# A change to a kernel

A Trainium2 kernel in raw Bass. Each change is traced through the code before it is run; then its result is given, and at the end why.

## The inputs

From the reference program:

~~~python
kernel_name = 'mk_xattn_ffn_d1_seqx_r4_750c02'
~~~

The reference program's inputs, by name, type and shape:

~~~text
x: float32 [16, 128, 512]
ctx_2048: float32 [16, 128, 512]
L0_xattn_w_in: float32 [384, 128]
L0_xattn_b_in: float32 [384]
L0_xattn_w_out: float32 [128, 128]
L0_xattn_b_out: float32 [128]
L0_xattn_w_ct: float32 [128, 128]
L0_xattn_b_ct: float32 [128]
L0_ffn_Wr: float32 [16, 512]
L0_ffn_bias: float32 [16]
L0_ffn_Wg: float32 [16, 512, 256]
L0_ffn_Wu: float32 [16, 512, 256]
L0_ffn_Wd: float32 [16, 256, 512]
L0_ffn_sWg: float32 [512, 256]
L0_ffn_sWu: float32 [512, 256]
L0_ffn_sWd: float32 [256, 512]
~~~

## The kernel

This version passes the check below. Parts that the changes do not touch are left out, as marked.

~~~python
from contextlib import ExitStack
import concourse.bass as bass
from concourse import mybir
F32 = mybir.dt.float32
BF16 = mybir.dt.bfloat16
I32 = mybir.dt.int32
ALU = mybir.AluOpType
ACT = mybir.ActivationFunctionType
AX = mybir.AxisListType
P = 128
SEQS, T = 16, 512
HEADS, D = 8, 16
LOCAL = 64
QB = T // P
EPS = 1e-5
EXPERTS, INNER = 16, 256
TOKENS = SEQS * P
BLOCKS = 2 * TOKENS // P + EXPERTS - 1
Q_PARTS = (0, 0, 1, 0, 1, 2)
K_PARTS = (0, 1, 0, 2, 1, 0)
STACK = 6 * D
UNITS = 2 * QB
MASKED = -1e38
C_ID, C_IOTA, C_REV, C_TILE, C_ONE, C_ROW1, C_SPARE, C_HALF, C_END = 0, 128, 256, 272, 304, 320, 321, 322, 323
B_ID, B_MASK, B_TRI, B_ONES, B_SEL, B_ZERO, B_END = 0, 128, 384, 512, 640, 896, 1152
W_Q, W_K, W_V, W_O, W_CT, W_R, W_BIAS, W_END = 0, 128, 256, 384, 640, 768, 832, 840
BQ, BK, BV0, BV1, BO, BCT, BR = range(W_BIAS, W_BIAS + 7)
TABLE = 5 * BLOCKS
class Turn:
    def __init__(self, first, trip, step):
        self.first, self.trip, self.step = first, trip, step
        self.n = first if isinstance(trip, int) and trip == 0 else trip * step + first
        self.buf = first % step
        self.round = trip + first // step
    def plus(self, d):
        return Turn(self.first + d, self.trip, self.step)
def after(eng, sem, count):
    if isinstance(count, int) and count <= 0:
        return
    eng.wait_ge(sem, count)
def window(block):
    lo, hi = max(0, P * block - LOCAL), min(T, P * block + P + LOCAL)
    return lo, hi - lo, lo - (P * block - LOCAL)
def xattn_moe_kernel(nc, x, ctx_in, const_f, const_b, w_small, w_gu, w_d, sw_gu, sw_d, out):
    es = ExitStack()
    with es:
        def sb(name, shape, dt=F32):
            return es.enter_context(nc.sbuf_tensor(name, shape, dt))
        def sem(name):
            return es.enter_context(nc.semaphore(name))
        xn_rows = nc.dram_tensor("xn_rows", (TOKENS, T), F32).ap()
        out_rows = out.rearrange("a p t -> (a p) t")
        wgu = sb("wgu", [P, EXPERTS * 4 * 512])
        X = sb("X", [P, SEQS, T])
# ... lines 55 to 64 left out
        y_out = sb("y_out", [P, 2, T])
# ... lines 66 to 81 left out
        kstack = [over([HEADS, T], BF16) for _ in range(3)]
        vaug = [over([QB, HEADS, 32]) for _ in range(3)]
        enc = [over([T]) for _ in range(3)]
        xn1 = over([T])
        qparts = over([3, T], BF16)
        kparts = over([3, T], BF16)
        qres = over([T])
        kres = over([T])
# ... lines 90 to 106 left out
        wsm = over([W_END])
# ... lines 108 to 136 left out
        before = wd_flat[:, 0:BLOCKS * EXPERTS].rearrange("p (b e) -> p b e", b=BLOCKS)
        table = wd_flat[:, 1500:1500 + TABLE]
        hot_block = wd_flat[:, 1750:1750 + 4 * BLOCKS].bitcast(BF16).rearrange("p (q b) -> p q b", q=8)
        bank = [es.enter_context(nc.psum_tensor(f"bank{i}", [P, 512], F32)) for i in range(8)]
        s1, s2, oacc, misc = bank[0:2], bank[2:4], bank[4:6], bank[6:8]
# ... lines 142 to 149 left out
        wd_in = [sem(f"wd_in{i}") for i in range(2)]
        y_stored = [sem(f"y_stored{i}") for i in range(2)]
        gathered = [sem(f"gathered{i}") for i in range(2)]
        added = [sem(f"added{i}") for i in range(2)]
        spare_stored = sem("spare_stored")
        setup = sem("setup")
        beff_mm, beff_ready = sem("beff_mm"), sem("beff_ready")
        stats1, mom1, eps1, rstd1, xn1_ready = (sem(s) for s in ("stats1", "mom1", "eps1", "rstd1", "xn1_ready"))
        stats2, mom2, eps2, rstd2, xn2_ready = (sem(s) for s in ("stats2", "mom2", "eps2", "rstd2", "xn2_ready"))
        q_mm, k_mm, v_mm = sem("q_mm"), sem("k_mm"), sem("v_mm")
        q_p1, q_res, q_p2, q_p3 = sem("q_p1"), sem("q_res"), sem("q_p2"), sem("q_p3")
        k_p1, k_res, k_p2, k_p3 = sem("k_p1"), sem("k_res"), sem("k_p2"), sem("k_p3")
        v_ready = sem("v_ready")
        s1_ready, rowmax = sem("s1_ready"), sem("rowmax")
        m_step, m_mm, m_rows = sem("m_step"), sem("m_mm"), sem("m_rows")
        s2_ready, exp_ready, pv_done = sem("s2_ready"), sem("exp_ready"), sem("pv_done")
        o_copied = [sem(f"o_copied{i}") for i in range(2)]
        dens_in = [sem(f"dens_in{i}") for i in range(3)]
        recips_in = [sem(f"recips_in{i}") for i in range(3)]
        den_mm, recip_step, o_ready = sem("den_mm"), sem("recip_step"), sem("o_ready")
        cut_ready = sem("cut_ready")
        proj_mm, relu_ready, gated_ready = sem("proj_mm"), sem("relu_ready"), sem("gated_ready")
# ... lines 172 to 184 left out
        def mask(blk):
            lo, w, off = window(blk)
            return cb[:, B_MASK + off:B_MASK + off + w]
        STACK_DMAS = 12 * 16
        DVE, PE, POOL, SP = (sem(f"passed_{e}") for e in ("dve", "pe", "pool", "sp"))
        def stand(eng, own, sem, count):
            after(eng, sem, count)
            if not isinstance(count, int):
                eng.sem_inc(own, 1)
        def attention_steps(eng, step):
            for i in range(-2, 4):
                step(Turn(i, 0, 3))
            with eng.Fori(0, 3) as trip:
                for k in range(3):
                    step(Turn(4 + k, trip, 3))
            for i in range(13, 19):
                step(Turn(i, 0, 3))
        def rowmax_unit(i, u):
            e = i if u < UNITS - 2 else i.plus(1)
            return (e, (u + 2) % UNITS) if has(e, 0) else None
        def has(i, d):
            return not isinstance(i.n, int) or 0 <= i.n + d < SEQS
        block = es.enter_context(nc.Block())
        @block.sync
        def _(sp):
            sp.dma_start(wsm, w_small).then_inc(weights_in, 16)
            sp.dma_start(X[:, 0, :], x[0]).then_inc(x_in[0], 16)
            sp.dma_start(cf[:], const_f).then_inc(consts_in, 16)
# ... lines 213 to 216 left out
            sp.dma_start(swd[:], sw_d).then_inc(shared_in, 16)
            def send(stack, parts, groups, sem):
                for g in groups:
                    which = (Q_PARTS if stack is qstack else K_PARTS)[g]
                    sp.dma_start(stack[sem[1]][D * g:D * g + D, :, :], parts[:, which, :]).then_inc(sem[0], 16)
            def step(i):
                d = i.plus(1)
                def denominators(g):
                    c = i.plus(-2)
                    sp.wait_ge(o_copied[g], c.n + 1)
                    sp.dma_start(dens[64 * g:64 * g + 64, :], ounorm[g][D:P:32, :]).then_inc(dens_in[c.buf], 16)
                c = i.plus(-2)
                if has(i, -2):
                    denominators(0)
                if has(i, 1):
                    stand(sp, SP, s2_ready, 2 * UNITS * (i.n - 1))
                    to = (stack_in[d.buf], d.buf)
                    sp.wait_ge(q_p1, d.n + 1)
                    send(qstack, qparts, (0, 1, 3), to)
                if has(i, -2):
                    denominators(1)
                if has(i, 1):
                    sp.wait_ge(q_p2, d.n + 1)
                    send(qstack, qparts, (2, 4), to)
                    sp.wait_ge(q_p3, d.n + 1)
                    send(qstack, qparts, (5,), to)
                if has(i, -2):
                    sp.wait_ge(recip_step, 5 * (c.n + 1))
                    for p in range(3):
                        sp.dma_start(recip_rows[HEADS * p:HEADS * p + HEADS, :],
                                     recip_parts[:, p, :]).then_inc(recips_in[c.buf], 16)
                if has(i, 1):
                    sp.wait_ge(k_p1, d.n + 1)
                    send(kstack, kparts, (0, 2, 5), to)
                    sp.wait_ge(k_p2, d.n + 1)
                    send(kstack, kparts, (1, 4), to)
                    sp.wait_ge(k_p3, d.n + 1)
                    send(kstack, kparts, (3,), to)
                if has(i, -3):
                    e = i.plus(-3)
                    sp.wait_ge(xn2_ready, e.n + 1)
                    sp.dma_start(xn_rows[bass.ds(e.n * P, P), :], xn2).then_inc(xn_stored[e.buf], 16)
                if has(i, 0):
                    after(sp, gated_ready, i.n - 2)
                    sp.dma_start(enc[i.buf], ctx_in[bass.ds(i.n, 1), :, :].rearrange("a p t -> (a p) t")
                                 ).then_inc(enc_in[i.buf], 16)
                    sp.wait_ge(m_rows, i.n + 1)
                    sp.dma_start(qstack[i.buf][STACK:STACK + 3, :, :], mrows[0:96, :]).then_inc(max_in[i.buf], 16)
            attention_steps(sp, step)
            sp.wait_ge(l_ready, SEQS)
# ... lines 267 to 272 left out
            def load_wd(k):
                stand(sp, SP, dn_mm, k.n - 1)
                e = sp.value_load(expert_i[0:1, bass.ds(k.n - SEQS, 1)], min_val=0, max_val=EXPERTS - 1)
                sp.dma_start(wd[:, k.buf, :, :].rearrange("p c n -> p (c n)"),
                             w_d[bass.ds(e, 1), :, :].rearrange("a p n -> (a p) n")).then_inc(wd_in[k.buf], 16)
# ... lines 278 to 282 left out
        def _(pool):
            pool.wait_ge(consts_in, 32)
            def inverse_deviation(which, n, mom, eps, out_sem):
                stand(pool, POOL, mom, n + 1)
                nc.gpsimd.tensor_scalar(epsd[:, which:which + 1], moments[:, which, 1:2], EPS, None,
                                        ALU.add).then_inc(eps, 1)
                pool.wait_ge(eps, n + 1)
                nc.gpsimd.tensor_tensor(rstd[:, which:which + 1], epsd[:, which:which + 1],
                                        cf[:, C_HALF:C_HALF + 1], ALU.pow).then_inc(out_sem, 1)
            def third_part(n, res, to, p2_sem, p3_sem):
                stand(pool, POOL, p2_sem, n + 1)
                nc.gpsimd.tensor_tensor(to[:, 2, :], res, to[:, 1, :], ALU.subtract).then_inc(p3_sem, 1)
            def split_reciprocals(c):
                v = nc.gpsimd
                pool.wait_ge(recip_step, 5 * c.n + 1)
                v.tensor_copy(recip_parts[:, 0, :], recips).then_inc(recip_step, 1)
                pool.wait_ge(recip_step, 5 * c.n + 2)
                v.tensor_tensor(recip_res, recips, recip_parts[:, 0, :], ALU.subtract).then_inc(recip_step, 1)
                pool.wait_ge(recip_step, 5 * c.n + 3)
                v.tensor_copy(recip_parts[:, 1, :], recip_res).then_inc(recip_step, 1)
                pool.wait_ge(recip_step, 5 * c.n + 4)
                v.tensor_tensor(recip_parts[:, 2, :], recip_res, recip_parts[:, 1, :],
                                ALU.subtract).then_inc(recip_step, 1)
            def split_max(a):
                v = nc.gpsimd
                neg = negmax.rearrange("p a b -> p (a b)")
                stand(pool, POOL, m_mm, a.n)
                pool.wait_ge(rowmax, 2 * UNITS * (a.n + 1))
                v.tensor_copy(mparts[:, 0, :], neg).then_inc(m_step, 1)
                pool.wait_ge(m_step, 4 * a.n + 1)
                v.tensor_tensor(mres, neg, mparts[:, 0, :], ALU.subtract).then_inc(m_step, 1)
                pool.wait_ge(m_step, 4 * a.n + 2)
                v.tensor_copy(mparts[:, 1, :], mres).then_inc(m_step, 1)
                pool.wait_ge(m_step, 4 * a.n + 3)
                v.tensor_tensor(mparts[:, 2, :], mres, mparts[:, 1, :], ALU.subtract).then_inc(m_step, 1)
            def cut_band(b, u):
                blk = u // 2
                _, w, off = window(blk)
                stand(pool, POOL, exp_ready, 2 * UNITS * b.n + 2 * u + 2)
                before, behind = probs[u % 4][:, :, 0:P - off], probs[u % 4][:, :, P - off:w]
                nc.gpsimd.affine_select(out=before, in_=before, compare_op=ALU.is_ge, fill=0.0, base=off,
                                        pattern=[[0, 4], [1, P - off]], channel_multiplier=-1)
                nc.gpsimd.affine_select(out=behind, in_=behind, compare_op=ALU.is_ge, fill=0.0, base=0,
                                        pattern=[[0, 4], [-1, w - P + off]],
                                        channel_multiplier=1).then_inc(cut_ready, 1)
            def step(i):
                for u in range(UNITS):
                    if u == 3 and has(i, 1):
                        third_part(i.n + 1, kres, kparts, k_p2, k_p3)
                    if has(i, -1):
                        cut_band(i.plus(-1), u)
                    if u == 1 and has(i, 1):
                        third_part(i.n + 1, qres, qparts, q_p2, q_p3)
                    if u == 1 and has(i, -3):
                        inverse_deviation(1, i.n - 3, mom2, eps2, rstd2)
                    if u == 2 and has(i, -2):
                        split_reciprocals(i.plus(-2))
                    if u == 4 and has(i, 2):
                        inverse_deviation(0, i.n + 2, mom1, eps1, rstd1)
                    if u == 5 and has(i, 0):
                        split_max(i)
            attention_steps(pool, step)
            pool.wait_ge(tables_ready, 1)
            def gather(k):
                stand(pool, POOL, gathered[k.buf], 16 * (k.round - SEQS // 2))
                nc.gpsimd.tensor_copy(gather_now[:, k.buf:k.buf + 1],
                                      gather_i[:, bass.ds(k.n - SEQS, 1)]).then_inc(gather_set, 1)
                pool.wait_ge(gather_set, k.n - SEQS + 1)
                stand(pool, POOL, t_mm, k.n - 1)
                nc.gpsimd.indirect_dma_start(
                    rows[:, k.buf, :], None, xn_rows[:, :],
                    bass.IndirectOffsetOnAxis(ap=gather_now[:, k.buf:k.buf + 1], axis=0),
                    bounds_check=TOKENS - 1, oob_is_err=True).then_inc(gathered[k.buf], 16)
            def add_rows(k):
                for b in range(2):
                    stand(pool, POOL, added[b], 16 * ((k.round if b or not k.buf else k.round + 1) - SEQS // 2))
                nc.gpsimd.tensor_copy(scatter_now[:, k.buf:k.buf + 1],
                                      scatter_i[:, bass.ds(k.n - SEQS, 1)]).then_inc(scatter_set, 1)
                stand(pool, POOL, scatter_set, k.n - SEQS + 1)
                stand(pool, POOL, y_ready, k.n + 1)
                nc.gpsimd.indirect_dma_start(
                    out_rows[:, :], bass.IndirectOffsetOnAxis(ap=scatter_now[:, k.buf:k.buf + 1], axis=0),
                    y_out[:, k.buf, :], None, bounds_check=TOKENS + P - 1, oob_is_err=True,
                    compute_op=ALU.add).then_inc(added[k.buf], 16)
            AHEAD = 4
            for k in range(AHEAD):
                gather(Turn(SEQS + k, 0, 2))
            pool.wait_ge(spare_stored, 16)
            for b in range(2):
                pool.wait_ge(y_stored[b], 16 * (SEQS // 2))
            for k in range(2):
                add_rows(Turn(SEQS + k, 0, 2))
# ... lines 375 to 383 left out
            for b in range(2):
                pool.wait_ge(added[b], 16 * len(range(b, BLOCKS, 2)))
        @block.tensor
        def _(pe):
            mm = nc.tensor.matmul
            pe.wait_ge(weights_in, 16)
            for g in range(2):
                last = mm(misc[0][:, 0:1], wsm[:, W_O + P * g:W_O + P * g + P], wsm[:, BV0 + g:BV0 + g + 1],
                          start=(g == 0), stop=(g == 1))
            last.then_inc(beff_mm, 1)
            pe.wait_ge(consts_in, 32)
            pe.wait_ge(setup, 7)
            def step(i):
                b, c, d, e = i.plus(-1), i.plus(-2), i.plus(1), i.plus(-3)
                for u in range(UNITS):
                    if rowmax_unit(i, u):
                        a, au = rowmax_unit(i, u)
                        blk, hg = au // 2, au % 2
                        lo, w, _ = window(blk)
                        if au == 0:
                            pe.wait_ge(stack_in[a.buf], STACK_DMAS * (a.round + 1))
                        for half in range(2):
                            r = 2 * UNITS * a.n + 2 * au + half
                            after(pe, rowmax, r - 1)
                            for j in range(2):
                                h = 4 * hg + 2 * half + j
                                o = s1[half][:, 256 * j:256 * j + w]
                                mm(o, qstack[a.buf][0:STACK, h, P * blk:P * blk + P],
                                   kstack[a.buf][0:STACK, h, lo:lo + w], start=True, stop=False)
                                last = mm(o, identb, mask(blk), start=False, stop=True)
                            last.then_inc(s1_ready, 1)
                    if has(i, -1):
                        blk, hg = u // 2, u % 2
                        lo, w, _ = window(blk)
                        if u == 0:
                            pe.wait_ge(max_in[b.buf], 16 * (b.round + 1))
                        for half in range(2):
                            r = 2 * UNITS * b.n + 2 * u + half
                            after(pe, exp_ready, r - 1)
                            for j in range(2):
                                h = 4 * hg + 2 * half + j
                                o = s2[half][:, 256 * j:256 * j + w]
                                last = mm(o, kstack[b.buf][0:STACK + 3, h, P * blk:P * blk + P],
                                          qstack[b.buf][0:STACK + 3, h, lo:lo + w], start=True, stop=True)
                            last.then_inc(s2_ready, 1)
                    if u < 2 and has(i, -2):
                        attend_values(c, UNITS - 2 + u)
                    if u >= 2 and has(i, -1):
                        attend_values(b, u - 2)
                    between(i, u)
            def between(i, u):
                a, b, c, d, e = i, i.plus(-1), i.plus(-2), i.plus(1), i.plus(-3)
                if u == 0 and has(i, 1):
                    pe.wait_ge(xn1_ready, d.n + 1)
                    after(pe, k_res, d.n)
                    after(pe, m_rows, d.n - 1)
                    after(pe, l_ready, d.n - 4)
                    mm(misc[1][:], wsm[:, W_Q:W_Q + P], xn1, start=True, stop=True).then_inc(q_mm, 1)
                if u == 1 and has(i, 1):
                    after(pe, v_ready, d.n)
                    after(pe, x2_ready, d.n - 3)
                    if isinstance(d.n, int) and d.n == 0:
                        pe.wait_ge(beff_ready, 1)
                    for k in range(QB):
                        last = mm(misc[0][:, P * k:P * k + P], xn1[:, P * k:P * k + P], wsm[:, W_V:W_V + P],
                                  start=True, stop=True)
                    last.then_inc(v_mm, 1)
                if u == 2 and has(i, 1):
                    pe.wait_ge(q_res, d.n + 1)
                    mm(misc[1][:], wsm[:, W_K:W_K + P], xn1, start=True, stop=True).then_inc(k_mm, 1)
                if u == 3 and has(i, -3):
                    pe.wait_ge(xn2_ready, e.n + 1)
                    if has(i, 1):
                        pe.wait_ge(k_res, d.n + 1)
                    after(pe, l_ready, e.n)
                    for k in range(4):
                        last = nc.tensor.transpose(misc[1][:, P * k:P * k + P], xn2[:, P * k:P * k + P], ident)
                    last.then_inc(xt_mm, 1)
                if u == 4 and has(i, -3):
# ... lines 463 to 470 left out
                if u == 5 and has(i, -2):
# ... lines 472 to 474 left out
                    elif has(i, 1):
                        pe.wait_ge(v_ready, d.n + 1)
                        pe.wait_ge(k_res, d.n + 1)
                    for g in range(2):
                        mm(misc[g][:], cb[0:3 * HEADS, B_SEL + P * g:B_SEL + P * g + P], recip_rows[0:3 * HEADS, :],
                           start=True, stop=True).then_inc(den_mm, 1)
                if u == 6 and has(i, -2):
                    pe.wait_ge(o_ready, 2 * c.n + 2)
                    for g in range(2):
                        last = mm(misc[0][:], wsm[:, W_O + P * g:W_O + P * g + P], onorm[g],
                                  start=(g == 0), stop=(g == 1))
                    last.then_inc(proj_mm, 1)
                if u == 6 and has(i, 0):
                    if not has(i, -2) and has(i, 1):
                        pe.wait_ge(k_res, d.n + 1)
                    pe.wait_ge(m_step, 4 * (a.n + 1))
                    nc.tensor.transpose(misc[1][:].bitcast(BF16)[0:96, 0:P],
                                        mparts.rearrange("p a b -> p (a b)"), identb).then_inc(m_mm, 1)
                if u == 7 and has(i, -3):
                    if has(i, 0):
                        pe.wait_ge(m_rows, a.n + 1)
                    stand(pe, PE, lt_ready, e.n + 1)
                    nc.tensor.transpose(misc[1][:, 0:EXPERTS], logitT[0:EXPERTS, :],
                                        cf[0:EXPERTS, C_ID:C_ID + EXPERTS]).then_inc(l_mm, 1)
                if u == 7 and has(i, -2):
                    pe.wait_ge(gated_ready, c.n + 1)
                    mm(misc[0][:], wsm[:, W_CT:W_CT + P], gated, start=True, stop=True).then_inc(ct_mm, 1)
            def attend_values(b, u):
                blk, hg = u // 2, u % 2
                lo, w, _ = window(blk)
                pe.wait_ge(cut_ready, UNITS * b.n + u + 1)
                if u == 0:
                    pe.wait_ge(v_ready, b.n + 1)
# ... lines 508 to 517 left out
            def turn_rows(k, shared):
                if shared:
                    pe.wait_ge(rows_in[k.buf], 16 * (k.round + 1))
                else:
                    pe.wait_ge(gathered[k.buf], 16 * (k.round - SEQS // 2 + 1))
                after(pe, t_ready, k.n - 1)
                for c in range(4):
                    last = nc.tensor.transpose(tb[k.buf][:, P * c:P * c + P], rows[:, k.buf, P * c:P * c + P], ident)
                last.then_inc(t_mm, 1)
            def gate_up(k, shared, between=None):
                pe.wait_ge(t_ready, k.n + 1)
                after(pe, act_ready, k.n - 1)
                if not shared:
                    e = pe.value_load(expert_i[0:1, bass.ds(k.n - SEQS, 1)], min_val=0, max_val=EXPERTS - 1)
                for c in range(4):
                    w = swgu[:, c, :] if shared else wgu[:, bass.ds(e * 2048 + 512 * c, 512)]
                    last = mm(gb[k.buf][:], rowsT[:, k.buf, c, :], w, start=(c == 0), stop=(c == 3))
                    if c == 2 and between:
                        turn_act(between)
                last.then_inc(gu_mm, 1)
            def turn_act(k):
                pe.wait_ge(act_ready, k.n + 1)
                after(pe, at_ready, k.n - 1)
                for c in range(2):
                    o = INNER * k.buf + P * c
                    last = nc.tensor.transpose(ab[:, o:o + P], act_in[:, k.buf, P * c:P * c + P], ident)
                last.then_inc(at_mm, 1)
            def down(k, shared):
                pe.wait_ge(at_ready, k.n + 1)
                after(pe, y_ready, k.n - 1)
                if not shared:
                    pe.wait_ge(wd_in[k.buf], 16 * (k.round - SEQS // 2 + 1))
                for c in range(2):
                    w = swd[:, c, :] if shared else wd[:, k.buf, c, :]
                    last = mm(yb[k.buf][:], actT[:, k.buf, c, :], w, start=(c == 0), stop=(c == 1))
                last.then_inc(dn_mm, 1)
# ... lines 554 to 571 left out
            def chunk(trip):
                pe.wait_ge(hot_ready, trip + 1)
                for q in range(8):
                    last = mm(rb[:, 0:TABLE], hot_row[:, q, :], hot_col[:, q, :, :].rearrange("p g b -> p (g b)"),
                              start=False, stop=False)
                last.then_inc(table_mm, 1)
            def tables():
                mm(rb[:, 0:TABLE], cb[:, B_ONES:B_ONES + P], cb[:, B_ZERO:B_ZERO + TABLE], start=False,
                   stop=True).then_inc(table_mm, 1)
            pe.wait_ge(shared_in, 32)
            turn_rows(Turn(0, 0, 2), True)
            def pe_step(k, shared):
                if not shared and k.first == SEQS:
                    pe.wait_ge(experts_in, 16 * EXPERTS)
                prev = k.plus(-1)
                prev_shared = shared or (k.first == SEQS and isinstance(k.trip, int))
                gate_up(k, shared, prev)
                if not (isinstance(k.n, int) and k.n == SEQS + BLOCKS - 1):
                    turn_rows(k.plus(1), shared and not (isinstance(k.n, int) and k.n == SEQS - 1))
                down(prev, prev_shared)
# ... lines 592 to 613 left out
        def _(act):
            act.wait_ge(weights_in, 16)
            act.wait_ge(beff_mm, 1)
            nc.scalar.activation(beff, misc[0][:, 0:1], ACT.Identity, bias=wsm[:, BO:BO + 1]).then_inc(beff_ready, 1)
            act.wait_ge(beff_ready, 1)
            def copy_out(c, hg):
                act.wait_ge(pv_done, UNITS * c.n + UNITS - 1 + hg)
                after(act, o_ready, 2 * c.n)
                nc.scalar.copy(ounorm[hg], oacc[hg][:]).then_inc(o_copied[hg], 1)
            def step(i):
                b, c, d, e = i.plus(-1), i.plus(-2), i.plus(1), i.plus(-3)
                for u in range(UNITS):
                    if has(i, -1):
                        blk = u // 2
                        _, w, _ = window(blk)
                        after(act, pv_done, UNITS * b.n + u - 3)
                        for half in range(2):
                            act.wait_ge(s2_ready, 2 * UNITS * b.n + 2 * u + half + 1)
                            nc.scalar.activation(
                                probs[u % 4][:, 2 * half:2 * half + 2, 0:w],
                                s2[half][:].rearrange("p (j c) -> p j c", j=2)[:, :, 0:w],
                                ACT.Exp, scale=D ** -0.5).then_inc(exp_ready, 1)
                    if u < 2 and has(i, -2):
                        copy_out(c, u)
                    if u == 0 and has(i, 1):
                        act.wait_ge(q_mm, d.n + 1)
                        first_part_free(d)
                        nc.scalar.activation(qparts[:, 0, :], misc[1][:], ACT.Identity,
                                             bias=wsm[:, BQ:BQ + 1]).then_inc(q_p1, 1)
                    if u == 1 and has(i, 1):
                        act.wait_ge(q_res, d.n + 1)
                        nc.scalar.copy(qparts[:, 1, :], qres).then_inc(q_p2, 1)
                        act.wait_ge(v_mm, d.n + 1)
                        nc.scalar.copy(vaug[d.buf][:, :, :, 0:D].rearrange("p b h d -> p (b h) d"),
                                       misc[0][:].rearrange("p (g d) -> p g d", d=D)).then_inc(v_ready, 1)
                    if u == 2 and has(i, 1):
                        act.wait_ge(k_mm, d.n + 1)
                        nc.scalar.activation(kparts[:, 0, :], misc[1][:], ACT.Identity,
                                             bias=wsm[:, BK:BK + 1]).then_inc(k_p1, 1)
                    if u == 3 and has(i, 1):
                        act.wait_ge(k_res, d.n + 1)
                        nc.scalar.copy(kparts[:, 1, :], kres).then_inc(k_p2, 1)
                    if u == 3 and has(i, -3):
                        act.wait_ge(xt_mm, e.n + 1)
                        nc.scalar.copy(xn2T.rearrange("p a b -> p (a b)"), misc[1][:]).then_inc(xt_ready, 1)
                    if u == 4 and has(i, -3):
                        act.wait_ge(router_mm, e.n + 1)
                        nc.scalar.activation(logitT[0:EXPERTS, :], misc[0][0:EXPERTS, 0:P], ACT.Identity,
                                             bias=wsm[0:EXPERTS, BR:BR + 1]).then_inc(lt_ready, 1)
                    if u == 6 and has(i, -2):
                        act.wait_ge(proj_mm, c.n + 1)
                        after(act, gated_ready, c.n)
                        nc.scalar.activation(relu_o, misc[0][:], ACT.Relu, bias=beff).then_inc(relu_ready, 1)
            def first_part_free(d):
                prev = d.plus(-1)
                if not isinstance(d.n, int) or d.n >= 1:
                    act.wait_ge(stack_in[prev.buf], STACK_DMAS * (prev.round + 1))
            attention_steps(act, step)
            tb, gb, ab = bank[0:2], bank[2:4], bank[4]
            act.wait_ge(setup, 8)
            act.dma_start(out_rows[TOKENS:TOKENS + P, :], y_out[:, 1, :]).then_inc(spare_stored, 16)
            for b in range(3):
                act.wait_ge(xn_stored[b], 16 * len(range(b, SEQS, 3)))
            def load_rows(k):
                after(act, t_mm, k.n - 1)
                act.dma_start(rows[:, k.buf, :], xn_rows[bass.ds(k.n * P, P), :]).then_inc(rows_in[k.buf], 16)
            def rows_copy(k):
                act.wait_ge(t_mm, k.n + 1)
                after(act, gu_mm, k.n - 1)
                nc.scalar.copy(rowsT[:, k.buf, :, :].rearrange("p a b -> p (a b)"), tb[k.buf][:]).then_inc(t_ready, 1)
            def act_copy(k):
                act.wait_ge(at_mm, k.n + 1)
                after(act, dn_mm, k.n - 1)
                nc.scalar.copy(actT[:, k.buf, :, :].rearrange("p a b -> p (a b)"),
                               ab[:, INNER * k.buf:INNER * k.buf + INNER]).then_inc(at_ready, 1)
            def silu(k):
                act.wait_ge(gu_mm, k.n + 1)
                after(act, at_mm, k.n - 1)
                nc.scalar.activation(act_in[:, k.buf, :], gb[k.buf][:, 0:INNER], ACT.Silu).then_inc(silu_ready, 1)
            def store_shared(k):
                act.wait_ge(y_ready, k.n + 1)
                act.dma_start(out_rows[bass.ds(k.n * P, P), :], y_out[:, k.buf, :]).then_inc(y_stored[k.buf], 16)
            load_rows(Turn(0, 0, 2))
            load_rows(Turn(1, 0, 2))
# ... lines 698 to 700 left out
            def step_experts(k, load, store):
                act_copy(k.plus(-1))
                rows_copy(k.plus(1))
                if load:
                    load_rows(k.plus(2))
                silu(k)
                if store:
                    store_shared(k.plus(-1))
# ... lines 709 to 723 left out
            last = Turn(SEQS + BLOCKS - 1, 0, 2)
            act_copy(last.plus(-1))
            silu(last)
            act_copy(last)
        @block.vector
        def _(dve):
            v = nc.vector
            for b in range(3):
                v.memset(kstack[b][STACK:STACK + 3, :, :], 1.0).then_inc(setup, 1)
                v.memset(vaug[b][:, :, :, D:2 * D], 1.0).then_inc(setup, 1)
            dve.wait_ge(consts_in, 32)
            v.tensor_copy(cb[:], cb_f).then_inc(setup, 1)
            v.memset(y_out[:, 1, :], 0.0).then_inc(setup, 1)
            dve.wait_ge(weights_in, 16)
            def normalise(which, n, src, dst, rstd_sem, ready):
                dve.wait_ge(rstd_sem, n + 1)
                v.tensor_scalar(dst, src, moments[:, which, 0:1], rstd[:, which:which + 1],
                                ALU.subtract, ALU.mult).then_inc(ready, 1)
            def moments_of(which, n, src, st, mom, before):
                stand(dve, DVE, before, n)
                v.bn_stats(stats[:, which, :], src).then_inc(st, 1)
                stand(dve, DVE, st, n + 1)
                v.bn_aggr(moments[:, which, :], stats[:, which, :]).then_inc(mom, 1)
            def seq(n):
                return X[:, bass.ds(n, 1), :].rearrange("p a t -> p (a t)")
            def maximum(s, su, half):
                blk, hg = su // 2, su % 2
                _, w, _ = window(blk)
                h = 4 * hg + 2 * half
                dve.wait_ge(s1_ready, 2 * UNITS * s.n + 2 * su + half + 1)
                v.tensor_reduce(negmax[:, h:h + 2, blk:blk + 1],
                                s1[half][:].rearrange("p (j c) -> p j c", j=2)[:, :, 0:w],
                                AX.X, ALU.max, negate=True).then_inc(rowmax, 1)
            def reciprocals(c):
                dve.wait_ge(dens_in[c.buf], 32 * (c.round + 1))
                if not isinstance(c.n, int) or c.n >= 1:
                    prev = c.plus(-1)
                    stand(dve, DVE, recips_in[prev.buf], 48 * (prev.round + 1))
                v.reciprocal(recips, dens).then_inc(recip_step, 1)
            def step(i):
                a, c, d, e, f = i, i.plus(-2), i.plus(1), i.plus(-3), i.plus(2)
                for u in range(UNITS):
                    if u == 0 and has(i, -3):
                        dve.wait_ge(ct_mm, e.n + 1)
                        v.scalar_tensor_tensor(seq(e.n), misc[0][:], wsm[:, BCT:BCT + 1], seq(e.n),
                                               ALU.add, ALU.add).then_inc(x2_ready, 1)
                    if u == UNITS - 2 and has(i, 0):
                        dve.wait_ge(m_step, 4 * a.n + 2)
                    if rowmax_unit(i, u):
                        maximum(*rowmax_unit(i, u), 0)
                    if u == 7 and has(i, -2):
                        dve.wait_ge(relu_ready, c.n + 1)
                        dve.wait_ge(enc_in[c.buf], 16 * (c.round + 1))
                        v.tensor_tensor(gated, relu_o, enc[c.buf], ALU.mult).then_inc(gated_ready, 1)
                    if rowmax_unit(i, u):
                        maximum(*rowmax_unit(i, u), 1)
                    if u == 0 and has(i, 1):
                        dve.wait_ge(q_p1, d.n + 1)
                        after(dve, q_p3, d.n)
                        v.scalar_tensor_tensor(qres, misc[1][:], wsm[:, BQ:BQ + 1], qparts[:, 0, :],
                                               ALU.add, ALU.subtract).then_inc(q_res, 1)
                    if u == 1 and has(i, -3):
                        stand(dve, DVE, x2_ready, e.n + 1)
                        moments_of(1, e.n, seq(e.n), stats2, mom2, xn2_ready)
                    if u == 2 and has(i, -2):
                        reciprocals(c)
                    if u == 2 and has(i, -3):
                        if not isinstance(e.n, int) or e.n >= 1:
                            prev = e.plus(-1)
                            dve.wait_ge(xn_stored[prev.buf], 16 * (prev.round + 1))
                            dve.wait_ge(xt_mm, e.n)
                        normalise(1, e.n, seq(e.n), xn2, rstd2, xn2_ready)
                    if u == 2 and has(i, 1):
                        dve.wait_ge(k_p1, d.n + 1)
                        after(dve, k_p3, d.n)
                        v.scalar_tensor_tensor(kres, misc[1][:], wsm[:, BK:BK + 1], kparts[:, 0, :],
                                               ALU.add, ALU.subtract).then_inc(k_res, 1)
                    if u == 3 and has(i, 2):
                        if isinstance(f.n, int) and f.n in (0, 1, 4):
                            dve.wait_ge(x_in[{0: 0, 1: 1, 4: 2}[f.n]], 16)
                        moments_of(0, f.n, seq(f.n), stats1, mom1, xn1_ready)
                    if u == 5 and has(i, -2):
                        for g in range(2):
                            dve.wait_ge(den_mm, 2 * c.n + g + 1)
                            v.tensor_tensor(onorm[g], ounorm[g], misc[g][:], ALU.mult).then_inc(o_ready, 1)
                    if u == 5 and has(i, 2):
                        if has(i, 1):
                            dve.wait_ge(k_mm, d.n + 1)
                        normalise(0, f.n, seq(f.n), xn1, rstd1, xn1_ready)
                    if u == 6 and has(i, 0):
                        dve.wait_ge(m_mm, a.n + 1)
                        if not isinstance(a.n, int) or a.n >= 1:
                            prev = a.plus(-1)
                            dve.wait_ge(max_in[prev.buf], 16 * (prev.round + 1))
                        v.tensor_copy(mrows[0:96, :], misc[1][:].bitcast(BF16)[0:96, 0:P]).then_inc(m_rows, 1)
                if has(i, -3):
                    dve.wait_ge(l_mm, e.n + 1)
                    v.tensor_copy(logits[:, bass.ds(e.n, 1), :].rearrange("p a t -> p (a t)"),
                                  misc[1][:, 0:EXPERTS]).then_inc(l_ready, 1)
            attention_steps(dve, step)
            yb, gb, rb = bank[5:7], bank[2:4], bank[7]
            linked = [0]
            def link(ins):
                linked[0] += 1
                ins.then_inc(route, 1)
                dve.wait_ge(route, linked[0])
            def each(ap):
                return ap.unsqueeze(2).to_broadcast([P, SEQS, EXPERTS])
            def flat(ap):
                return ap.rearrange("p a b -> p (a b)")
            def routing_choice():
                rev = cf[:, C_REV:C_REV + EXPERTS].unsqueeze(1).to_broadcast([P, SEQS, EXPERTS])
                dve.wait_ge(l_ready, SEQS)
                link(v.tensor_reduce(pick[:, 0, :], logits[:], AX.X, ALU.max))
                v.tensor_tensor(logits[:], logits[:], each(pick[:, 0, :]), ALU.subtract).then_inc(shifted, 1)
                dve.wait_ge(exp_done, 1)
                link(v.tensor_reduce(pick[:, 0, :], logits[:], AX.X, ALU.add))
                link(v.reciprocal(pick[:, 1, :], pick[:, 0, :]))
                link(v.tensor_tensor(logits[:], logits[:], each(pick[:, 1, :]), ALU.mult))
                for k in range(2):
# ... lines 844 to 848 left out
                    if k == 0:
                        link(v.scalar_tensor_tensor(flat(logits[:]), flat(hot[:, 0, :, :]), -2.0,
                                                    flat(logits[:]), ALU.mult, ALU.add))
                v.tensor_tensor(member[:], hot[:, 0, :, :], hot[:, 1, :, :], ALU.add).then_inc(member_ready, 1)
            def routing_slots():
                link(v.tensor_tensor(pick[:, 0, :], top[:, 0, :], top[:, 1, :], ALU.add))
# ... lines 855 to 907 left out
            def routing_tables():
                dve.wait_ge(table_mm, 6)
                link(v.tensor_copy(table, rb[:, 0:TABLE]))
                part = lambda g: table[:, g * BLOCKS:(g + 1) * BLOCKS]
                link(v.scalar_tensor_tensor(slot[:, 0, :], part(0), float(P), part(1), ALU.mult, ALU.add))
                link(v.tensor_scalar(slot[:, 1, :], slot[:, 0, :], 0.0, cf[:, C_SPARE:C_SPARE + 1],
                                     ALU.is_equal, ALU.mult))
                v.tensor_scalar(gather_i[:], slot[:, 0, :], -1.0, 0.0, ALU.add, ALU.max)
                v.scalar_tensor_tensor(scatter_i[:], slot[:, 0, :], -1.0, slot[:, 1, :], ALU.add, ALU.add)
                link(v.tensor_tensor(slot[:, 2, :], part(2), part(3), ALU.add))
                v.tensor_tensor(gate_of[:], slot[:, 2, :], part(4), ALU.add).then_inc(tables_ready, 1)
            def activate(k):
                dve.wait_ge(silu_ready, k.n + 1)
                v.tensor_tensor(act_in[:, k.buf, :], act_in[:, k.buf, :], gb[k.buf][:, INNER:2 * INNER],
                                ALU.mult).then_inc(act_ready, 1)
            def result(k, shared):
                dve.wait_ge(dn_mm, k.n + 1)
                if shared or k.first in (SEQS, SEQS + 1) and isinstance(k.trip, int):
                    after(dve, y_stored[k.buf], 16 * k.round)
                else:
                    dve.wait_ge(added[k.buf], 16 * (k.round - SEQS // 2))
                if shared:
                    v.tensor_tensor(y_out[:, k.buf, :], yb[k.buf][:], seq(k.n), ALU.add).then_inc(y_ready, 1)
                else:
                    v.tensor_scalar(y_out[:, k.buf, :], yb[k.buf][:], gate_of[:, bass.ds(k.n - SEQS, 1)],
                                    None, ALU.mult).then_inc(y_ready, 1)
            def step_experts(k, shared):
                activate(k)
                result(k.plus(-1), shared)
# ... lines 937 to 979 left out
def kernel(**inputs):
# ... lines 981 to 1012 left out
    args = [nc.dram_tensor(k, v.shape, mybir.dt.from_np(v.dtype), kind="ExternalInput").ap()
            for k, v in arrays.items()]
    out = nc.dram_tensor("out", (SEQS + 1, P, T), F32, kind="ExternalOutput").ap()
# ... lines 1016 to 1019 left out
~~~

## The check

Each version is built for the chip and then run in the instruction-level simulator with its race detector on. The run must end, and the outputs must be finite and agree with the reference within bounds. A version can fail by a data race, a semaphore race, a deadlock, NaN or inf, wrong values, a read of memory that it has not written, or a refusal by the build. The simulator fills memory that was never written with NaN and refuses most reads of bytes that still belong to an earlier tile.

## Change 1, to the kernel above

~~~diff
--- before.py
+++ after.py
@@ -153,6 +153,7 @@
         added = [sem(f"added{i}") for i in range(2)]
         spare_stored = sem("spare_stored")
         setup = sem("setup")
+        ones_set = sem("ones_set")
         beff_mm, beff_ready = sem("beff_mm"), sem("beff_ready")
         stats1, mom1, eps1, rstd1, xn1_ready = (sem(s) for s in ("stats1", "mom1", "eps1", "rstd1", "xn1_ready"))
         stats2, mom2, eps2, rstd2, xn2_ready = (sem(s) for s in ("stats2", "mom2", "eps2", "rstd2", "xn2_ready"))
@@ -240,14 +241,15 @@
                     send(qstack, qparts, (2, 4), to)
                     sp.wait_ge(q_p3, d.n + 1)
                     send(qstack, qparts, (5,), to)
+                if has(i, 1):
+                    sp.wait_ge(k_p1, d.n + 1)
+                    send(kstack, kparts, (0, 2, 5), to)
                 if has(i, -2):
                     sp.wait_ge(recip_step, 5 * (c.n + 1))
                     for p in range(3):
                         sp.dma_start(recip_rows[HEADS * p:HEADS * p + HEADS, :],
                                      recip_parts[:, p, :]).then_inc(recips_in[c.buf], 16)
                 if has(i, 1):
-                    sp.wait_ge(k_p1, d.n + 1)
-                    send(kstack, kparts, (0, 2, 5), to)
                     sp.wait_ge(k_p2, d.n + 1)
                     send(kstack, kparts, (1, 4), to)
                     sp.wait_ge(k_p3, d.n + 1)
@@ -294,11 +296,11 @@
                 nc.gpsimd.tensor_tensor(to[:, 2, :], res, to[:, 1, :], ALU.subtract).then_inc(p3_sem, 1)
             def split_reciprocals(c):
                 v = nc.gpsimd
-                pool.wait_ge(recip_step, 5 * c.n + 1)
+                stand(pool, POOL, recip_step, 5 * c.n + 1)
                 v.tensor_copy(recip_parts[:, 0, :], recips).then_inc(recip_step, 1)
                 pool.wait_ge(recip_step, 5 * c.n + 2)
                 v.tensor_tensor(recip_res, recips, recip_parts[:, 0, :], ALU.subtract).then_inc(recip_step, 1)
-                pool.wait_ge(recip_step, 5 * c.n + 3)
+                stand(pool, POOL, recip_step, 5 * c.n + 3)
                 v.tensor_copy(recip_parts[:, 1, :], recip_res).then_inc(recip_step, 1)
                 pool.wait_ge(recip_step, 5 * c.n + 4)
                 v.tensor_tensor(recip_parts[:, 2, :], recip_res, recip_parts[:, 1, :],
@@ -307,11 +309,11 @@
                 v = nc.gpsimd
                 neg = negmax.rearrange("p a b -> p (a b)")
                 stand(pool, POOL, m_mm, a.n)
-                pool.wait_ge(rowmax, 2 * UNITS * (a.n + 1))
+                stand(pool, POOL, rowmax, 2 * UNITS * (a.n + 1))
                 v.tensor_copy(mparts[:, 0, :], neg).then_inc(m_step, 1)
                 pool.wait_ge(m_step, 4 * a.n + 1)
                 v.tensor_tensor(mres, neg, mparts[:, 0, :], ALU.subtract).then_inc(m_step, 1)
-                pool.wait_ge(m_step, 4 * a.n + 2)
+                stand(pool, POOL, m_step, 4 * a.n + 2)
                 v.tensor_copy(mparts[:, 1, :], mres).then_inc(m_step, 1)
                 pool.wait_ge(m_step, 4 * a.n + 3)
                 v.tensor_tensor(mparts[:, 2, :], mres, mparts[:, 1, :], ALU.subtract).then_inc(m_step, 1)
@@ -327,6 +329,8 @@
                                         channel_multiplier=1).then_inc(cut_ready, 1)
             def step(i):
                 for u in range(UNITS):
+                    if u == 2 and has(i, -2):
+                        split_reciprocals(i.plus(-2))
                     if u == 3 and has(i, 1):
                         third_part(i.n + 1, kres, kparts, k_p2, k_p3)
                     if has(i, -1):
@@ -335,12 +339,12 @@
                         third_part(i.n + 1, qres, qparts, q_p2, q_p3)
                     if u == 1 and has(i, -3):
                         inverse_deviation(1, i.n - 3, mom2, eps2, rstd2)
-                    if u == 2 and has(i, -2):
-                        split_reciprocals(i.plus(-2))
                     if u == 4 and has(i, 2):
                         inverse_deviation(0, i.n + 2, mom1, eps1, rstd1)
                     if u == 5 and has(i, 0):
                         split_max(i)
+                if isinstance(i.n, int) and i.n <= 0:
+                    nc.gpsimd.memset(kstack[i.n + 2][STACK:STACK + 3, :, :], 1.0).then_inc(ones_set, 1)
             attention_steps(pool, step)
             pool.wait_ge(tables_ready, 1)
             def gather(k):
@@ -392,7 +396,7 @@
                           start=(g == 0), stop=(g == 1))
             last.then_inc(beff_mm, 1)
             pe.wait_ge(consts_in, 32)
-            pe.wait_ge(setup, 7)
+            pe.wait_ge(setup, 5)
             def step(i):
                 b, c, d, e = i.plus(-1), i.plus(-2), i.plus(1), i.plus(-3)
                 for u in range(UNITS):
@@ -415,6 +419,8 @@
                     if has(i, -1):
                         blk, hg = u // 2, u % 2
                         lo, w, _ = window(blk)
+                        if u == 0 and isinstance(b.n, int) and b.n < 3:
+                            pe.wait_ge(ones_set, b.n + 1)
                         if u == 0:
                             pe.wait_ge(max_in[b.buf], 16 * (b.round + 1))
                         for half in range(2):
@@ -440,6 +446,9 @@
                     after(pe, l_ready, d.n - 4)
                     mm(misc[1][:], wsm[:, W_Q:W_Q + P], xn1, start=True, stop=True).then_inc(q_mm, 1)
                 if u == 1 and has(i, 1):
+                    pe.wait_ge(q_res, d.n + 1)
+                    mm(misc[1][:], wsm[:, W_K:W_K + P], xn1, start=True, stop=True).then_inc(k_mm, 1)
+                if u == 2 and has(i, 1):
                     after(pe, v_ready, d.n)
                     after(pe, x2_ready, d.n - 3)
                     if isinstance(d.n, int) and d.n == 0:
@@ -448,9 +457,6 @@
                         last = mm(misc[0][:, P * k:P * k + P], xn1[:, P * k:P * k + P], wsm[:, W_V:W_V + P],
                                   start=True, stop=True)
                     last.then_inc(v_mm, 1)
-                if u == 2 and has(i, 1):
-                    pe.wait_ge(q_res, d.n + 1)
-                    mm(misc[1][:], wsm[:, W_K:W_K + P], xn1, start=True, stop=True).then_inc(k_mm, 1)
                 if u == 3 and has(i, -3):
                     pe.wait_ge(xn2_ready, e.n + 1)
                     if has(i, 1):
@@ -485,7 +491,9 @@
                                   start=(g == 0), stop=(g == 1))
                     last.then_inc(proj_mm, 1)
                 if u == 6 and has(i, 0):
-                    if not has(i, -2) and has(i, 1):
+                    if has(i, -2):
+                        pe.wait_ge(o_ready, 2 * c.n + 2)
+                    elif has(i, 1):
                         pe.wait_ge(k_res, d.n + 1)
                     pe.wait_ge(m_step, 4 * (a.n + 1))
                     nc.tensor.transpose(misc[1][:].bitcast(BF16)[0:96, 0:P],
@@ -643,16 +651,15 @@
                     if u == 1 and has(i, 1):
                         act.wait_ge(q_res, d.n + 1)
                         nc.scalar.copy(qparts[:, 1, :], qres).then_inc(q_p2, 1)
+                        act.wait_ge(k_mm, d.n + 1)
+                        nc.scalar.activation(kparts[:, 0, :], misc[1][:], ACT.Identity,
+                                             bias=wsm[:, BK:BK + 1]).then_inc(k_p1, 1)
+                    if u == 2 and has(i, 1):
+                        act.wait_ge(k_res, d.n + 1)
+                        nc.scalar.copy(kparts[:, 1, :], kres).then_inc(k_p2, 1)
                         act.wait_ge(v_mm, d.n + 1)
                         nc.scalar.copy(vaug[d.buf][:, :, :, 0:D].rearrange("p b h d -> p (b h) d"),
                                        misc[0][:].rearrange("p (g d) -> p g d", d=D)).then_inc(v_ready, 1)
-                    if u == 2 and has(i, 1):
-                        act.wait_ge(k_mm, d.n + 1)
-                        nc.scalar.activation(kparts[:, 0, :], misc[1][:], ACT.Identity,
-                                             bias=wsm[:, BK:BK + 1]).then_inc(k_p1, 1)
-                    if u == 3 and has(i, 1):
-                        act.wait_ge(k_res, d.n + 1)
-                        nc.scalar.copy(kparts[:, 1, :], kres).then_inc(k_p2, 1)
                     if u == 3 and has(i, -3):
                         act.wait_ge(xt_mm, e.n + 1)
                         nc.scalar.copy(xn2T.rearrange("p a b -> p (a b)"), misc[1][:]).then_inc(xt_ready, 1)
@@ -670,7 +677,7 @@
                     act.wait_ge(stack_in[prev.buf], STACK_DMAS * (prev.round + 1))
             attention_steps(act, step)
             tb, gb, ab = bank[0:2], bank[2:4], bank[4]
-            act.wait_ge(setup, 8)
+            act.wait_ge(setup, 5)
             act.dma_start(out_rows[TOKENS:TOKENS + P, :], y_out[:, 1, :]).then_inc(spare_stored, 16)
             for b in range(3):
                 act.wait_ge(xn_stored[b], 16 * len(range(b, SEQS, 3)))
@@ -729,11 +736,10 @@
         def _(dve):
             v = nc.vector
             for b in range(3):
-                v.memset(kstack[b][STACK:STACK + 3, :, :], 1.0).then_inc(setup, 1)
                 v.memset(vaug[b][:, :, :, D:2 * D], 1.0).then_inc(setup, 1)
+            v.memset(y_out[:, 1, :], 0.0).then_inc(setup, 1)
             dve.wait_ge(consts_in, 32)
             v.tensor_copy(cb[:], cb_f).then_inc(setup, 1)
-            v.memset(y_out[:, 1, :], 0.0).then_inc(setup, 1)
             dve.wait_ge(weights_in, 16)
             def normalise(which, n, src, dst, rstd_sem, ready):
                 dve.wait_ge(rstd_sem, n + 1)
@@ -769,12 +775,12 @@
                                                ALU.add, ALU.add).then_inc(x2_ready, 1)
                     if u == UNITS - 2 and has(i, 0):
                         dve.wait_ge(m_step, 4 * a.n + 2)
-                    if rowmax_unit(i, u):
-                        maximum(*rowmax_unit(i, u), 0)
                     if u == 7 and has(i, -2):
                         dve.wait_ge(relu_ready, c.n + 1)
                         dve.wait_ge(enc_in[c.buf], 16 * (c.round + 1))
                         v.tensor_tensor(gated, relu_o, enc[c.buf], ALU.mult).then_inc(gated_ready, 1)
+                    if rowmax_unit(i, u):
+                        maximum(*rowmax_unit(i, u), 0)
                     if rowmax_unit(i, u):
                         maximum(*rowmax_unit(i, u), 1)
                     if u == 0 and has(i, 1):
@@ -787,17 +793,17 @@
                         moments_of(1, e.n, seq(e.n), stats2, mom2, xn2_ready)
                     if u == 2 and has(i, -2):
                         reciprocals(c)
+                    if u == 2 and has(i, 1):
+                        dve.wait_ge(k_p1, d.n + 1)
+                        after(dve, k_p3, d.n)
+                        v.scalar_tensor_tensor(kres, misc[1][:], wsm[:, BK:BK + 1], kparts[:, 0, :],
+                                               ALU.add, ALU.subtract).then_inc(k_res, 1)
                     if u == 2 and has(i, -3):
                         if not isinstance(e.n, int) or e.n >= 1:
                             prev = e.plus(-1)
                             dve.wait_ge(xn_stored[prev.buf], 16 * (prev.round + 1))
                             dve.wait_ge(xt_mm, e.n)
                         normalise(1, e.n, seq(e.n), xn2, rstd2, xn2_ready)
-                    if u == 2 and has(i, 1):
-                        dve.wait_ge(k_p1, d.n + 1)
-                        after(dve, k_p3, d.n)
-                        v.scalar_tensor_tensor(kres, misc[1][:], wsm[:, BK:BK + 1], kparts[:, 0, :],
-                                               ALU.add, ALU.subtract).then_inc(k_res, 1)
                     if u == 3 and has(i, 2):
                         if isinstance(f.n, int) and f.n in (0, 1, 4):
                             dve.wait_ge(x_in[{0: 0, 1: 1, 4: 2}[f.n]], 16)
@@ -808,7 +814,7 @@
                             v.tensor_tensor(onorm[g], ounorm[g], misc[g][:], ALU.mult).then_inc(o_ready, 1)
                     if u == 5 and has(i, 2):
                         if has(i, 1):
-                            dve.wait_ge(k_mm, d.n + 1)
+                            dve.wait_ge(v_mm, d.n + 1)
                         normalise(0, f.n, seq(f.n), xn1, rstd1, xn1_ready)
                     if u == 6 and has(i, 0):
                         dve.wait_ge(m_mm, a.n + 1)
~~~

### Trace

**Step 1. Hunks in order.**
1. New semaphore `ones_set`.
2. SP: the K send of groups (0, 2, 5), on `k_p1`, moves ahead of the `recip_rows` DMAs.
3. Pool: four `wait_ge` in `split_reciprocals` and `split_max` become `stand`.
4. Pool: `split_reciprocals` moves to the top of u=2; memsets of `kstack[i.n + 2][96:99]` move here, on `ones_set`.
5. PE: `setup` 7→5; wait on `ones_set`; K matmul (`misc[1]`) to u=1, V matmuls (`misc[0]`) to u=2; `o_ready` wait before the max transpose.
6. ACT: `kparts[:, 0]` at u=1; `kparts[:, 1]`, then the `vaug` copy, at u=2; `setup` 8→5.
7. DVE: setup reordered; `gated` ahead of both maxima at u=7; `kres` ahead of `normalise(1)`; the `xn1` overwrite waits on `v_mm`.

**Step 2. `setup` counts.** DVE increments: three `vaug` memsets, the `y_out` memset, the `cb` copy, total 5. PE and ACT both wait for the full 5, which covers `cb` and `y_out[:, 1, :]`. Closed.

**Step 3. Ones rows.** Integer steps -2, -1, 0 fill buffers 0, 1, 2; steps 13 to 18 fail `i.n <= 0`. `Turn(b).buf` for b=0,1,2 is 0,1,2. PE waits `ones_set >= b.n + 1` at steps 1, 2, 3, all unrolled. The memset is SBUF, starting at partition 96, legal for GpSimd. The stack DMAs write partitions 0 to 95, as do the `s1` reads. Does PE step 1 stall? Pool's step -1 ends after `third_part` and `inverse_deviation(0, 1)`, which need nothing from PE step 1. The read of 99 rows is ordered.

**Step 4. `stand`.** It is `after` plus, where the count is not an integer, an increment of `POOL`, which no printed line waits on. The integer counts are 5c+1, 5c+3, 16(a+1), 4a+2, all positive, so no wait is dropped.

**Step 5. Cycle at u=2?** Take step i=5 (b=4, c=3, d=6).
- Pool now runs `split_reciprocals(3)` before `cut_band(4, 2)`; it needs `recip_step >= 16` from DVE `reciprocals` at u=2.
- DVE first runs two maxima needing `s1_ready` from PE u=2, which precede `attend_values(4, 0)`, and of the `cut_ready` counts that needs only unit 0's.
- `reciprocals` needs `dens_in` from SP `denominators(1)`, behind `q_p1` (ACT u=0) and `o_copied[1]` (ACT u=1, needing `pv_done` from PE u=1).
- SP then waits `q_p2`, `q_p3` (Pool u=1), `k_p1` (ACT u=1), `recip_step >= 20`.
- ACT u=1: `k_mm` comes from PE `between` u=1, after `q_res` from DVE u=0.
- ACT u=2: exps need `s2_ready` from PE u=2; `k_res` needs DVE u=2 after `reciprocals`; `v_mm` comes from PE u=2, waiting `v_ready >= 6` and `x2_ready >= 3`, both earlier.
- Pool u=3 `third_part` needs `k_p2` from ACT u=2.

Every edge points to an earlier or same unit without returning. At step -1, of b, c and d only d=0 exists: q_mm, q_p1, q_res, k_mm, k_p1, k_res, k_p2, v_mm (with `beff_ready`) form a chain.

**Step 6. Cycle at u=7?** DVE `gated` needs `relu_ready` (ACT u=6, `proj_mm` from PE u=6) and `enc_in`. PE u=7 issues `s1` half 0 after `rowmax >= r - 1`, the maxima of u=6, which DVE has passed. Half 1 needs the second of those. PE's `gated_ready` wait stands at the end of u=7, after the `s1` matmuls. Both engines progress.

**Step 7. `kparts[:, 0]` overwrite.** ACT writes it at u=1 of step i. Old readers: the stack DMAs of d-1, covered by `first_part_free(d)` at u=0 (`stack_in` at 192 per round, all twelve sends), and DVE `kres` of d-1, for which ACT itself waited `k_res` in the step before. `kparts[:, 1]` was read by Pool `third_part` of d-1; `after(dve, k_p3, d.n)` precedes `k_res`, which ACT waits on. The moved SP send targets `kstack[d.buf]` behind the unchanged `s2_ready` stand.

**Step 8. Bank `misc[1]`.** The K matmul waits `q_res >= d.n + 1`; DVE issued that after `q_p1`, so both readers of Q are complete. ACT reads K, then DVE after `k_p1`: no two engines on the bank together, which the Trainium skill's page "PSUM — Partial Sum Buffer" forbids. The u=3 transposes wait `k_res`. The added `o_ready` wait repeats the one a few lines above.

**Step 9. Bank `misc[0]`: the V write against earlier readers.** At u=0 DVE reads the `ct_mm` result of e=i-3 and raises `x2_ready` to e.n+1 = i-2. V waits `after(pe, x2_ready, d.n - 3)` = i-2. For i=5 that is 3 against e=2. Ordered.

**Step 10. Bank `misc[0]`: the V read against later writers.** ACT now copies V at the end of u=2. The next PE write is the router matmul at u=4: ACT reads `misc[0][0:EXPERTS, 0:P]` after `router_mm`. Its waits are in lines 463 to 470, left out. Printed facts: at u=3 PE waits `k_res`, not `v_ready`; its `s2` matmuls at u=4 wait `exp_ready >= r - 1`, r = 16b + 8 + half. Half 0 needs 16b+7, the first exp of unit 3; half 1 needs 16b+8, the second. Both were issued on ACT after the `vaug` copy. The same page states that ScalarE's queue is strict FIFO and that an attached increment fires on completion; that two later instructions completing imply the copy's read finished is not stated outright, and the Trainium skill does not say how a detector counts it. The router also consumes `xn2T`, copied by ACT at u=3, later still. Before the change the copy sat at the end of u=1 and was likewise followed only by later ACT work in the printed PE waits, so the distance shrinks from three units to two; the chain through `exp_ready` at u=4 remains.

**Step 11. `misc[0]` at u=5.** For steps -1 to 1 the block is `has(i, -2)` false, so no write. The printed `elif` waits `v_ready` and `k_res` at d.n+1; the branch above it is in lines 472 to 474, left out. At step 2 (c=0, no e) the printed branch guards the den matmuls. At steps -1, 0, 1 the next write is V of d+1, guarded by `after(pe, v_ready, d.n)`.

**Step 12. `vaug` copy, later.** Writes `vaug[d.buf]`, last read by `attend_values` of d-3 = c at u=0,1 of this step. ACT waits `pv_done >= 8c + 8` in `copy_out(c, 1)` at u=1, all units of c. Readers wait `v_ready >= b.n + 1` two steps on.

**Step 13. `xn1` overwrite.** Its readers are now Q, K, V in PE order. `v_mm` rides on the last V matmul, and the Trainium skill's page "TensorE: Matmul & The Clock Gate" states that matmuls end in program order. At step 14 (d=15) `has(i, 2)` is false, so no overwrite occurs.

**Step 14. DVE neighbours.** `kres` now follows `reciprocal` and precedes `normalise(1)`: buffers `recips`, `kres`, `xn2` are disjoint. `gated` now follows the `mrows` copy and precedes maxima into `negmax`; the `m_step >= 4a + 2` wait at u=6 still comes before those. `recip_parts` reuse stays behind the `recips_in` stand in `reciprocals`.

**Step 15. Weighing.** No count disagrees, no cycle appears, no space grows beyond one semaphore. The riskiest new access is ACT's later read of `misc[0]` against the router matmul; the printed line that orders it is `after(pe, exp_ready, r - 1)` at u=4, by way of ACT's queue. A race there is the possible fault; the forecast is a pass.

Verdict before the run: it passes the check (chance of passing: 72 in 100).

### Result

The version failed with a data race.

~~~text
RaceCondition: Serialization hazard (Pool instruction with Q7 core 6 writing SBUF partitions 96-111 then Pool instruction with Q7 core 0 writing SBUF partitions 96-111): the earlier instruction is Pool instruction #7 and engine Pool is only synchronized with Pool instructions through #6 when the current instruction issues; two Q7 cores both reading, or both writing, the same 16 SBUF partitions at the same time can corrupt data and hang the Pool engine (seen on trn2 hardware). Make the Pool engine wait for the earlier instruction's completion before it issues the current one.
Earlier instruction:
I-567 :  PL TensorTensor wait:S[eps1]>=1 out=[dt.float32@wgu_set+30873:[[32768, 128], [1, 1]]] in=[dt.float32@wgu_set+30875:[[32768, 128], [1, 1]], dt.float32@cf_set+322:[[323, 128], [1, 1]]] op=AluOpType.pow  update:S[rstd1]++1
Current instruction:
I-568 :  PL Memset out=[dt.bfloat16@wgu_set+6303744:[[65536, 3], [1, 4096]]] mode=Const constant=16256  update:S[ones_set]++1
~~~

## Trying a fix

Pool instruction #7 is the `ALU.pow` of `inverse_deviation(0, 0)` in step -2. It starts at partition 0, so core 6 serves partitions 96-111. The added `memset` starts at `STACK` = 96, so its core 0 serves those partitions. `eps1` >= 1 synchronizes Pool only through #6; Pool does not wait for #7 before the memset. The other added memsets follow the pow of n=1 and, in step 0, the last subtract of `split_max(0)`. The reverse side is open too: `third_part`, or `cut_band(0, 0)`, may start while a memset runs. A repair needs Pool waits on both sides: `rstd1` >= 1, 2, 3 and, in step 0, `m_step` >= 4 before; `ones_set` >= 1, 2, 3 after. Placing them round the memset keeps it in the steps and on Pool.

~~~diff
--- before.py
+++ after.py
@@ -345,5 +345,8 @@
                         split_max(i)
                 if isinstance(i.n, int) and i.n <= 0:
+                    pool.wait_ge(rstd1, i.n + 3)
+                    after(pool, m_step, 4 * (i.n + 1))
                     nc.gpsimd.memset(kstack[i.n + 2][STACK:STACK + 3, :, :], 1.0).then_inc(ones_set, 1)
+                    pool.wait_ge(ones_set, i.n + 3)
             attention_steps(pool, step)
             pool.wait_ge(tables_ready, 1)
~~~

Each memset now issues after the completion of the last Pool instruction before it, and the next one issues after the memset's completion. The counts are 1, 2, 3 for `rstd1` and `ones_set`; `after` drops -4 and 0 and waits for 4 in step 0. All are raised by Pool itself beforehand, so no cycle arises. No space is added. The remaining risk is a second fault, chiefly the later `vaug` copy against the left-out router waits. Chance of passing: 86 in 100.

The patched version passed the check.

The run confirms that waits on both sides of each memset satisfy the check; the patched version was not run on a chip. The patch cures the fault and keeps the three memsets on Pool and in their steps. It gives up the overlap of each memset with its Pool neighbours. At step 0 `rstd1` >= 3 adds nothing to `m_step` >= 4, which is raised later on the same engine. No run tested the waits before and after separately.

## Why change 1 failed

The rule comes from the message: two Q7 cores may not both read, or both write, the same 16 partitions at once, even where the bytes are disjoint, as `rstd` and `kstack` are. The Trainium skill's page "GPSIMD Engine Reference" states that consecutive Pool instructions are no barrier between cores. Before the change these memsets ran on DVE, so no Q7 core took part in them. By the message, a chip can corrupt data or hang; this version was not run on a chip.

The trace in hindsight. Step 3 fell short by an omission. It said "The memset is SBUF, starting at partition 96, legal for GpSimd" and closed with "The read of 99 rows is ordered." It checked the PE reader and the stack DMAs. The ordering of that read holds, but the step never asked whether the Pool instructions next to the memset were complete. Step 14 examined neighbours on DVE only, and no step examined the completion of the memset's neighbours on Pool.

The start partition of 96 should have raised the question of which core serves it, given that Pool's order does not order the cores. The added line had no wait before it and no later Pool wait on `ones_set`.

Step 15 therefore ranked the wrong access as riskiest. The patched version leaves the `misc[0]` copy and the router lines of step 10 unchanged and passes, so the check does not object there; that settles nothing about a chip. The count of 5 in step 2 and the buffers and `ones_set` counts in step 3 hold.

To carry over. When an instruction is moved onto GpSimd, compare the start partitions of its operands with those of the Pool instructions that may still run before it or start after it. Where different starts give the same 16 partitions to different cores, and both instructions read them or both write them, even on disjoint bytes, look for a wait on the earlier one's completion before the later one issues.
